# A change to a kernel

A Trainium2 kernel in Tile for eight cores. Each change is traced through the code before it is run; then its result is given, and at the end why.

## The inputs

From the reference program:

~~~python
kernel_name = 'mk_prb_d1_jaxref_r8_709e4a'
_drawn_inputs = setup_float32
def setup_float32(seed: int=0):
    np.random.seed(seed)
    _w = jnp.asarray
    def _L0_attn_setup():
        import jax, jax.numpy as jnp
        import numpy as np
        B, S, D = (4, 256, 256)
        H, HD = (16, 128)
        key = jax.random.key(0)
        ks = jax.random.split(key, 5)
        sd = 1.0 / np.sqrt(D)
        return {'hidden_states': jax.random.normal(ks[0], (B, S, D), dtype=jnp.float32), 'Wq': jax.random.uniform(ks[1], (D, H * HD), jnp.float32, -sd, sd), 'Wk': jax.random.uniform(ks[2], (D, H * HD), jnp.float32, -sd, sd), 'Wv': jax.random.uniform(ks[3], (D, H * HD), jnp.float32, -sd, sd), 'Wo': jax.random.uniform(ks[4], (H * HD, D), jnp.float32, -sd, sd)}
    _L0_attn_in = _L0_attn_setup()
    def _L0_ffn_setup():
        import jax, jax.numpy as jnp
        import numpy as np
        HID = 256
        INTER = 1024
        NEXP = 8
        TOPK = 2
        EPS = 1e-05
        def _mock_fused_moe(x, selected_experts, routing_weights, expert_weight):
            y = jnp.einsum('bsh,hd->bsd', x, expert_weight)
            scale = routing_weights.sum(axis=-1, keepdims=True)
            return y * scale
        key = jax.random.key(0)
        ks = jax.random.split(key, 6)
        s = lambda fan_in: 1.0 / np.sqrt(fan_in)
        return {'hidden_states': jax.random.normal(ks[0], (4, 512, HID), dtype=jnp.float32), 'gate_w': jax.random.uniform(ks[1], (HID, NEXP), jnp.float32, -s(HID), s(HID)), 'up_w': jax.random.uniform(ks[2], (HID, INTER), jnp.float32, -s(HID), s(HID)), 'down_w': jax.random.uniform(ks[3], (INTER, HID), jnp.float32, -s(INTER), s(INTER)), 'expert_weight': jax.random.normal(ks[4], (HID, HID), dtype=jnp.float32), 'ln_gamma': jnp.ones((HID,), jnp.float32), 'ln_beta': jnp.zeros((HID,), jnp.float32)}
    _L0_ffn_in = _L0_ffn_setup()
    _d = {'L0_attn_hidden_states': _L0_attn_in['hidden_states'], 'L0_attn_Wq': _L0_attn_in['Wq'], 'L0_attn_Wk': _L0_attn_in['Wk'], 'L0_attn_Wv': _L0_attn_in['Wv'], 'L0_attn_Wo': _L0_attn_in['Wo'], 'L0_ffn_gate_w': _L0_ffn_in['gate_w'], 'L0_ffn_up_w': _L0_ffn_in['up_w'], 'L0_ffn_down_w': _L0_ffn_in['down_w'], 'L0_ffn_expert_weight': _L0_ffn_in['expert_weight'], 'L0_ffn_ln_gamma': _L0_ffn_in['ln_gamma'], 'L0_ffn_ln_beta': _L0_ffn_in['ln_beta']}
    _x0 = _d['L0_attn_hidden_states']
    _d['L0_attn_hidden_states'] = jax.random.normal(jax.random.fold_in(jax.random.key(0), 1), (4, 1024, 256), dtype=_x0.dtype)
    del _x0
    return _d
def setup_float32(seed=0):
    import zlib
    import numpy as np
    out = dict(_drawn_inputs(seed))
    spreads = {'L0_ffn_ln_gamma': (1.0, 0.2), 'L0_ffn_ln_beta': (0.0, 0.1)}
    factors = {}
    for name, (base, spread) in spreads.items():
        noise = np.random.default_rng([zlib.crc32(name.encode()), seed]).standard_normal(out[name].shape)
        drawn = base * np.exp(spread * noise) if base else spread * noise
        out[name] = jnp.asarray(drawn.astype(out[name].dtype))
    for name, factor in factors.items():
        out[name] = (out[name] * factor).astype(out[name].dtype)
    return out
def setup_inputs():
    return {k: jnp.asarray(v).astype(jnp.bfloat16) for k, v in setup_float32(0).items()}
~~~

## The kernel

This version passes the check below.

~~~python
from contextlib import ExitStack
import concourse.bass as bass
from concourse import mybir
from concourse.libnrt import (
    PhysicalAddress,
    get_dma_mask_from_physical,
    logical_to_physical_core_id,
)
BF = mybir.dt.bfloat16
F32 = mybir.dt.float32
ACTF = mybir.ActivationFunctionType
ALU = mybir.AluOpType
POOL = mybir.EngineType.Pool
PE = mybir.EngineType.PE
DVE = mybir.EngineType.DVE
ACT = mybir.EngineType.Activation
S = 1024
NT = 8
D = 256
NH = 8
HD = 128
CH = 512
SCALE = HD ** -0.5
EPS = 1e-5
ALL = [list(range(8))]
def input_shard_spec():
    return {
        "L0_attn_hidden_states": (("core_a", "core_b"), None, None),
        "L0_attn_Wq": (None, "hbm"),
        "L0_attn_Wk": (None, "hbm"),
        "L0_attn_Wv": (None, "hbm"),
        "L0_attn_Wo": ("hbm", None),
    }
def rank0_phys(arm):
    lg, node = arm.logical, arm.node_id_4
    return logical_to_physical_core_id(lg % 128 - lg % 8, node & 1, trn_type="TRN2")
def send_to_rank0(tc, cc, sem, slot_ap, part):
    for arm in tc.SwitchCoreId([POOL]):
        target = rank0_phys(arm)
        pa = PhysicalAddress.from_phys(target)
        cc.remote_dma(
            slot_ap(arm.logical % 8), part, remote_sem=sem, pid=pa.pnc,
            routing_id=arm.pa.rid, dma_engine_mask=get_dma_mask_from_physical(arm.pa.phys, target),
        )
def wait_on_rank0(tc, cc, sem, recv):
    for arm in tc.SwitchCoreId([POOL]):
        if arm.logical % 8 == 0:
            target = rank0_phys(arm)
            total = 0
            for r in range(8):
                src = logical_to_physical_core_id(arm.logical % 128 + r, arm.node_id_4 & 1, trn_type="TRN2")
                total += bin(get_dma_mask_from_physical(src, target)).count("1")
            cc.wait_inc(sem, total, acquire=[recv])
def kernel(tc, ins, outs):
    nc = tc.nc
    x = ins["L0_attn_hidden_states"]
    out = outs[0]
    wq, wk, wv, wo = (ins["L0_attn_W" + c] for c in "qkvo")
    with ExitStack() as es:
        const = es.enter_context(tc.sbuf_pool(name="const", bufs=1))
        work = es.enter_context(tc.sbuf_pool(name="work", bufs=3))
        ps = es.enter_context(tc.psum_pool(name="ps", bufs=1))
        nc.scalar.preload_act_table_set("natural_log_exp_and_others")
        xt = const.tile([128, NT, D], BF, name="xt")
        def load_x(t):
            nc.sync.dma_start(out=xt[:, t:t + 2, :], in_=x[0, t * 128:(t + 2) * 128, :].rearrange("(t p) d -> p t d", p=128))
        def weight(eng, name, w, parts=1):
            t = const.tile([128, w.shape[0] // 128, w.shape[1]], BF, name=name)
            n = w.shape[1] // parts
            for i in range(parts):
                eng.dma_start(out=t[:, :, i * n:(i + 1) * n], in_=w[:, i * n:(i + 1) * n].rearrange("(k p) n -> p k n", p=128))
            return t
        load_x(0)
        load_x(2)
        wv_s = weight(nc.sync, "wv_s", wv, 2)
        load_x(4)
        load_x(6)
        wq_s = weight(nc.sync, "wq_s", wq)
        wk_s = weight(nc.sync, "wk_s", wk)
        pid = nc.partition_id()
        half = pid % 2
        epst = const.tile([128, 1], F32, name="epst")
        nc.vector.memset(epst[:], EPS)
        warm = const.tile([128, 512], BF, name="warm")
        nc.vector.memset(warm[:], 0.0)
        ident = const.tile([128, 128], BF, name="ident")
        nc.gpsimd.memset(ident[:], 1.0)
        nc.gpsimd.affine_select(out=ident[:], in_=ident[:], pattern=[[1, 128]], compare_op=ALU.is_equal, fill=0.0, base=0, channel_multiplier=-1)
        vaug = const.tile([128, NT, NH, 130], BF, name="vaug")
        nc.gpsimd.memset(vaug[:, :, :, 128:130], 1.0)
        resf = const.tile([128, NT, 256], BF, name="resf")
        nc.gpsimd.memset(resf[:].bitcast(F32), 0.0)
        recv0 = const.tile([128, 8, 4, 256], BF, name="recv0")
        recv1 = const.tile([128, 4, 8, 256], BF, name="recv1")
        nc.gpsimd.memset(recv0[:].bitcast(F32), 0.0)
        nc.gpsimd.memset(recv1[:].bitcast(F32), 0.0)
        cc = es.enter_context(tc.collective(replica_groups=ALL, shared_outs=[recv0[:], recv1[:]], sems=5))
        xnT = const.tile([128, 2, S], BF, name="xnT")
        xfT = const.tile([128, 2, 512], BF, name="xfT")
        qT = const.tile([128, NH, S], BF, name="qT")
        kT = const.tile([128, NH, S], BF, name="kT")
        oT = const.tile([128, NH, S], BF, name="oT")
        hT = const.tile([128, 8, 512], BF, name="hT")
        part = const.tile([128, NT, 256], BF, name="part")
        def bank(tag, dt=F32, cols=512):
            bufs = {"sp": 5, "op": 2}[tag]
            return ps.tile([128, cols], dt, name=tag, tag=tag, bufs=bufs)
        tpb = ps.tile([128, 4, 256], BF, name="tpb")
        tpn = [0]
        def tslot():
            tpn[0] += 1
            return tpb[:, tpn[0] % 4, :]
        es.enter_context(tc.manual_schedule(engines={PE, POOL, DVE, ACT}))
        cols = [0]
        def mm(o, lhsT, rhs, start, stop):
            nc.tensor.matmul(o, lhsT=lhsT, rhs=rhs, start=start, stop=stop)
            cols[0] += rhs.free_size()
        def tt(o, i, idn):
            nc.tensor.transpose(o, i, idn)
            cols[0] += 128
        late = []
        def defer(n, f):
            late.append((cols[0] + n, f))
        w_ps = bank("sp")
        def rstd_of(var_ap, r):
            nc.scalar.activation(out=r, in_=var_ap, func=ACTF.Ln, bias=epst[:])
            nc.scalar.activation(out=r, in_=r, func=ACTF.Exp, scale=-0.5)
        mvs = const.tile([128, NT, 2], F32, name="mvs")
        rss = const.tile([128, NT], F32, name="rss")
        def stats(t):
            st = work.tile([128, 6], F32, name="st", bufs=8)
            nc.vector.bn_stats(out=st[:], in_=xt[:, t, :])
            return lambda: nc.vector.bn_aggr(out=mvs[:, t, :], in_=st[:])
        def rstd(t, n):
            rstd_of(mvs[:, t:t + n, 1], rss[:, t:t + n])
        def apply(t):
            xn = work.tile([128, D], BF, name="xn", bufs=8)
            nc.vector.tensor_scalar(out=xn[:], in0=xt[:, t, :], scalar1=mvs[:, t, 0:1], scalar2=rss[:, t:t + 1], op0=ALU.subtract, op1=ALU.mult)
            return xn
        def ln_tr(t, xn):
            pt = tslot()
            for k in range(2):
                tt(pt[:, k * 128:(k + 1) * 128], xn[:, k * 128:(k + 1) * 128], ident[:])
            nc.vector.tensor_copy(out=xnT[:, :, t * 128:(t + 1) * 128], in_=pt.rearrange("p (k q) -> p k q", k=2))
        def proj_qk(w_s, dst, h, c, eng):
            p = bank("sp")
            for k in range(2):
                mm(p[:], lhsT=w_s[:, k, h * 128:(h + 1) * 128], rhs=xnT[:, k, c * CH:(c + 1) * CH], start=k == 0, stop=k == 1)
            eng(out=dst[:, h, c * CH:(c + 1) * CH], in_=p[:])
        def proj_v(t, g, eng=None):
            p = bank("sp")
            for k in range(2):
                mm(p[:], lhsT=xnT[:, k, t * 128:(t + 1) * 128], rhs=wv_s[:, k, g * 512:(g + 1) * 512], start=k == 0, stop=k == 1)
            (eng or nc.scalar.copy)(out=vaug[:, t, g * 4:(g + 1) * 4, 0:128], in_=p[:].rearrange("p (h d) -> p h d", h=4))
        def score_groups(c):
            d = 4 * c
            return [[(j, 0)] for j in range(d)] + [[(d, 0)], [(d + 1, 1), (d + 3, 3)], [(d + 2, 2)]]
        def scores(h, c, g, blocks):
            sp = bank("sp")
            pt = work.tile([128, CH], BF, name="pt", tag="pt", bufs=16)
            o = 0
            for (j, q0) in g:
                w = CH - q0 * 128
                mm(sp[:, o:o + w], lhsT=kT[:, h, j * 128:(j + 1) * 128], rhs=qT[:, h, c * CH + q0 * 128:(c + 1) * CH], start=True, stop=True)
                for q in range(q0, 4):
                    blocks[j, q] = pt[:, o + (q - q0) * 128:o + (q - q0 + 1) * 128]
                o += w
            nc.scalar.activation(out=pt[:, 0:o], in_=sp[:, 0:o], func=ACTF.Exp, scale=SCALE)
            for (j, q0) in g:
                if j >= 4 * c:
                    b = blocks[j, q0]
                    nc.gpsimd.affine_select(out=b, in_=b, pattern=[[1, 128]], compare_op=ALU.is_ge, fill=0.0, base=0, channel_multiplier=-1)
        opt = {}
        def pv(h, c, q, blocks):
            if q % 2 == 0:
                opt[h, c] = bank("op")
            op = opt[h, c][:].rearrange("p (i n) -> p i n", i=2)
            for j in range(4 * c + q + 1):
                mm(op[:, q % 2, 0:129], lhsT=blocks[j, q], rhs=vaug[:, j, h, 0:129], start=j == 0, stop=j == 4 * c + q)
            if q % 2 == 0:
                return
            rl = work.tile([128, 2], F32, name="rl")
            nc.vector.reciprocal(out=rl[:], in_=op[:, :, 128])
            ob = work.tile([128, 2, 128], BF, name="ob", bufs=4)
            nc.vector.tensor_tensor(out=ob[:], in0=op[:, :, 0:128], in1=rl[:].unsqueeze(2).broadcast_to([128, 2, 128]), op=ALU.mult)
            def tr():
                tp = tslot()
                for i in range(2):
                    tt(tp[:, i * 128:(i + 1) * 128], ob[:, i, :], ident[:])
                q0 = (4 * c + q - 1) * 128
                nc.vector.tensor_copy(out=oT[:, h, q0:q0 + 256], in_=tp)
            defer(2600, tr)
        def ffn_in(c):
            nc.vector.tensor_copy(out=xfT[:, :, c * 256:(c + 1) * 256], in_=xnT[:, :, bass.ds(c * 512 + half * 256, 256)])
        def ffn_up(c, m0):
            cs = slice(c * 256, (c + 1) * 256)
            p = bank("sp")
            for i in range(2):
                m = m0 + i
                for k in range(2):
                    mm(p[:, i * 256:(i + 1) * 256], lhsT=up_s[:, k, m * 128:(m + 1) * 128], rhs=xfT[:, k, cs], start=k == 0, stop=k == 1)
            r = work.tile([128, 512], BF, name="relu")
            nc.scalar.activation(out=r[:], in_=p[:], func=ACTF.Relu)
            r3 = r[:].rearrange("p (i n) -> p i n", i=2)
            nc.vector.tensor_tensor(out=hT[:, m0:m0 + 2, cs], in0=r3, in1=r3, op=ALU.mult)
        moes = {}
        def ffn_moe(t):
            p = bank("sp")
            for k in range(2):
                mm(p[:, 0:264], lhsT=xfT[:, k, t * 128:(t + 1) * 128], rhs=eg_s[:, k, :], start=k == 0, stop=k == 1)
            top = work.tile([128, 8], F32, name="top")
            nc.vector.max(out=top[:], in_=p[:, 256:264])
            sc = work.tile([128, 1], F32, name="sc")
            nc.vector.tensor_tensor(out=sc[:], in0=top[:, 0:1], in1=top[:, 1:2], op=ALU.add)
            moes[t] = work.tile([128, 256], F32, name="moe", bufs=4)
            nc.scalar.activation(out=moes[t][:], in_=p[:, 0:256], func=ACTF.Copy, scale=sc[:])
        def ffn_down(t):
            p = bank("sp")
            for m in range(8):
                mm(p[:, 0:256], lhsT=hT[:, m, t * 128:(t + 1) * 128], rhs=dn_s[:, m, :], start=m == 0, stop=m == 7)
            y = work.tile([128, 256], F32, name="y")
            nc.vector.tensor_tensor(out=y[:], in0=p[:, 0:256], in1=moes[t][:], op=ALU.add)
            st = work.tile([128, 6], F32, name="st2")
            mv = work.tile([128, 2], F32, name="mv2")
            nc.vector.bn_stats(out=st[:], in_=y[:])
            nc.vector.bn_aggr(out=mv[:], in_=st[:])
            r = work.tile([128, 1], F32, name="rs1")
            def norm():
                nc.vector.tensor_scalar(out=y[:], in0=y[:], scalar1=mv[:, 0:1], scalar2=r[:], op0=ALU.subtract, op1=ALU.mult)
                nc.gpsimd.tensor_tensor(out=y[:], in0=y[:], in1=gam[:], op=ALU.mult)
                nc.gpsimd.tensor_tensor(out=y[:], in0=y[:], in1=bet[:], op=ALU.add)
            defer(1500, lambda: rstd_of(mv[:, 1:2], r[:]))
            defer(2500, norm)
            defer(9000, lambda: nc.vector.tensor_tensor(out=resf[:, bass.ds((t // 2) * 4 + half * 2 + t % 2, 1), :], in0=y[:].unsqueeze(1), in1=xf[:, t:t + 1, :], op=ALU.add))
        wop = {}
        def wo_tile(t, hs, tag="sp"):
            if 0 in hs:
                wop[t] = bank(tag)
            for h in hs:
                mm(wop[t][:, 0:256], lhsT=oT[:, h, t * 128:(t + 1) * 128], rhs=wo_s[:, h, :], start=h == 0, stop=h == NH - 1)
            if NH - 1 in hs:
                nc.vector.tensor_tensor(out=part[:, t, :], in0=wop[t][:, 0:256], in1=resf[:, t, :], op=ALU.add)
        def out_tiles(t0, n, eng):
            for t in range(t0, t0 + n):
                o = work.tile([128, 4, 256], BF, name="fin", bufs=4)
                r = recv0[:, :, t, :] if t < 4 else recv1[:, t - 4, :, :]
                r = r.rearrange("p (b s) d -> p b s d", s=2)
                eng.tensor_tensor(out=o[:], in0=r[:, :, 0, :], in1=r[:, :, 1, :], op=ALU.add)
                nc.sync.dma_start(out=out[:, t * 128:(t + 1) * 128, :].rearrange("b p d -> p b d"), in_=o[:])
        def run(atom):
            atom()
            for e in list(late):
                if e[0] <= cols[0]:
                    late.remove(e)
                    e[1]()
        def flush():
            while late:
                late.pop(0)[1]()
        def mix(ss, os):
            done = 0
            for i, s in enumerate(ss):
                run(s)
                upto = (i + 1) * len(os) // len(ss)
                for o in os[done:upto]:
                    run(o)
                done = upto
        def merge(a, b):
            r, done = [], 0
            for i, o in enumerate(a):
                r.append(o)
                upto = (i + 1) * len(b) // len(a)
                r += b[done:upto]
                done = upto
            return r + b[done:]
        vcopy, acopy = nc.vector.tensor_copy, nc.scalar.copy
        P = lambda f, *a: (lambda: f(*a))
        def warm_up(n):
            for _ in range(n):
                nc.tensor.matmul(w_ps[:], lhsT=warm[:, 0:128], rhs=warm[:], start=True, stop=True)
        warm_up(8)
        g0, g1 = stats(0), stats(1)
        g0()
        g1()
        rstd(0, 2)
        g2 = stats(2)
        xn = [apply(0), apply(1)]
        ln_tr(0, xn[0])
        warm_up(1)
        ln_tr(1, xn[1])
        g3 = stats(3)
        g2()
        g3()
        rstd(2, 2)
        xn += [apply(2), apply(3)]
        proj_v(0, 0)
        proj_v(0, 1)
        ln_tr(2, xn[2])
        proj_v(1, 0)
        proj_v(1, 1)
        ln_tr(3, xn[3])
        eg_s = const.tile([128, 2, 264], BF, name="eg_s")
        nc.sync.dma_start(out=eg_s[:, :, 0:256], in_=ins["L0_ffn_expert_weight"][:, :].rearrange("(k p) n -> p k n", p=128))
        nc.sync.dma_start(out=eg_s[:, :, 256:264], in_=ins["L0_ffn_gate_w"][:, :].rearrange("(k p) n -> p k n", p=128))
        up_s = weight(nc.sync, "up_s", ins["L0_ffn_up_w"])
        dn_s = weight(nc.sync, "dn_s", ins["L0_ffn_down_w"])
        gam = const.tile([128, 256], BF, name="gam")
        bet = const.tile([128, 256], BF, name="bet")
        nc.sync.dma_start(out=gam[:], in_=ins["L0_ffn_ln_gamma"][:].partition_broadcast(128))
        nc.sync.dma_start(out=bet[:], in_=ins["L0_ffn_ln_beta"][:].partition_broadcast(128))
        wo_s = weight(nc.sync, "wo_s", wo)
        xf = const.tile([128, 4, D], BF, name="xf")
        for c in range(2):
            nc.sync.dma_start(
                out=xf[:, 2 * c:2 * c + 2, :],
                in_=x[0, bass.ds(c * 512 + half * 256, 256), :].rearrange("(t p) d -> p t d", p=128),
            )
        proj_v(2, 0)
        proj_v(2, 1)
        gs = [stats(t) for t in range(4, 8)]
        for g in gs:
            g()
        rstd(4, 4)
        xn += [apply(t) for t in range(4, 8)]
        proj_v(3, 0)
        proj_v(3, 1)
        proj_qk(wq_s, qT, 0, 0, vcopy)
        proj_qk(wk_s, kT, 0, 0, acopy)
        prev = None
        fill = [P(ln_tr, 4, xn[4]), P(ln_tr, 5, xn[5]), P(ln_tr, 6, xn[6]), P(ln_tr, 7, xn[7])]
        ffn_in(0)
        f2 = [P(ffn_up, 0, 0), P(ffn_up, 0, 2), P(ffn_up, 0, 4), P(ffn_up, 0, 6), P(ffn_moe, 0), P(ffn_moe, 1), P(ffn_down, 0), P(ffn_down, 1)]
        f3 = [P(proj_v, t, g) for t in range(4, 8) for g in range(2)]
        fill += [a for ab in zip(f3, f2) for a in ab]
        per = -(-len(fill) // NH)
        for h in range(NH):
            blocks = {}
            ss = [P(scores, h, 0, g, blocks) for g in score_groups(0)]
            nh, ncn = (h + 1, 0) if h + 1 < NH else (0, 1)
            os = [P(proj_qk, wq_s, qT, nh, ncn, vcopy), P(proj_qk, wk_s, kT, nh, ncn, acopy)]
            os += fill[h * per:(h + 1) * per]
            mix(ss, merge(os, [P(pv, h - 1, 0, q, prev) for q in range(4)] if h else []))
            prev = blocks
        ffn_in(1)
        fills = {
            2: [P(wo_tile, t, range(NH)) for t in range(0, 2)],
            3: [P(wo_tile, t, range(NH)) for t in range(2, 4)] + [lambda: send_to_rank0(tc, cc, cc.sems[0], lambda r: recv0[:, r, :, :], part[:, 0:4, :])],
            4: [P(ffn_up, 1, 0), P(ffn_up, 1, 2)],
            5: [P(ffn_up, 1, 4), P(ffn_up, 1, 6)],
            6: [P(ffn_moe, 2), P(ffn_moe, 3), P(ffn_down, 2), P(ffn_down, 3)],
        }
        fills[5] += [lambda: wait_on_rank0(tc, cc, cc.sems[0], recv0[:])]
        fills[6] = [P(out_tiles, 0, 1, nc.vector), P(ffn_moe, 2), P(ffn_moe, 3), P(out_tiles, 1, 1, nc.vector), P(ffn_down, 2), P(ffn_down, 3)]
        fills[7] = [P(out_tiles, 2, 1, nc.vector), P(out_tiles, 3, 1, nc.vector)]
        pc = (NH - 1, 0)
        for h in range(NH):
            blocks = {}
            ss = [P(scores, h, 1, g, blocks) for g in score_groups(1)]
            os = []
            if h + 1 < NH:
                os += [P(proj_qk, wq_s, qT, h + 1, 1, vcopy), P(proj_qk, wk_s, kT, h + 1, 1, vcopy)]
            os += fills.get(h, [])
            mix(ss, merge(os, [P(pv, pc[0], pc[1], q, prev) for q in range(4)]))
            prev, pc = blocks, (h, 1)
        L = range(NH - 1)
        for q in range(4):
            run(P(pv, NH - 1, 1, q, prev))
        for t in range(4, 8):
            run(P(wo_tile, t, L))
        flush()
        for t in range(4, 8):
            wo_tile(t, [NH - 1])
        for t in range(4, 8):
            send_to_rank0(tc, cc, cc.sems[t - 3], lambda r: recv1[:, t - 4, r, :], part[:, t, :])
        for t in range(4, 8):
            wait_on_rank0(tc, cc, cc.sems[t - 3], recv1[:, t - 4, :, :])
            out_tiles(t, 1, nc.vector)
~~~

## The check

Each version is built for the chip and then run in the instruction-level simulator with its race detector on. The run must end, and the outputs must be finite and agree with the reference within bounds. A version can fail by a data race, a semaphore race, a deadlock, NaN or inf, wrong values, a read of memory that it has not written, or a refusal by the build. The simulator fills memory that was never written with NaN and refuses most reads of bytes that still belong to an earlier tile. Tile gives a tile its slot at its first write; tiles of one tag take their slots in the order in which the code first writes them, while other ready work may be reordered; a deadlock over slots is found when the kernel is built.

## Change 1, to the kernel above

~~~diff
--- before.py
+++ after.py
@@ -22,6 +22,7 @@
 CH = 512
 SCALE = HD ** -0.5
 EPS = 1e-5
+CHUNKS = [(0, 4), (4, 2), (6, 2)]
 ALL = [list(range(8))]
 def input_shard_spec():
     return {
@@ -34,7 +35,7 @@
 def rank0_phys(arm):
     lg, node = arm.logical, arm.node_id_4
     return logical_to_physical_core_id(lg % 128 - lg % 8, node & 1, trn_type="TRN2")
-def send_to_rank0(tc, cc, sem, slot_ap, part):
+def send_to_rank0(tc, cc, sem, recv, slot_ap, part):
     for arm in tc.SwitchCoreId([POOL]):
         target = rank0_phys(arm)
         pa = PhysicalAddress.from_phys(target)
@@ -42,10 +43,7 @@
             slot_ap(arm.logical % 8), part, remote_sem=sem, pid=pa.pnc,
             routing_id=arm.pa.rid, dma_engine_mask=get_dma_mask_from_physical(arm.pa.phys, target),
         )
-def wait_on_rank0(tc, cc, sem, recv):
-    for arm in tc.SwitchCoreId([POOL]):
         if arm.logical % 8 == 0:
-            target = rank0_phys(arm)
             total = 0
             for r in range(8):
                 src = logical_to_physical_core_id(arm.logical % 128 + r, arm.node_id_4 & 1, trn_type="TRN2")
@@ -92,8 +90,6 @@
         nc.gpsimd.memset(resf[:].bitcast(F32), 0.0)
         recv0 = const.tile([128, 8, 4, 256], BF, name="recv0")
         recv1 = const.tile([128, 4, 8, 256], BF, name="recv1")
-        nc.gpsimd.memset(recv0[:].bitcast(F32), 0.0)
-        nc.gpsimd.memset(recv1[:].bitcast(F32), 0.0)
         cc = es.enter_context(tc.collective(replica_groups=ALL, shared_outs=[recv0[:], recv1[:]], sems=5))
         xnT = const.tile([128, 2, S], BF, name="xnT")
         xfT = const.tile([128, 2, 512], BF, name="xfT")
@@ -153,30 +149,41 @@
                 mm(p[:], lhsT=xnT[:, k, t * 128:(t + 1) * 128], rhs=wv_s[:, k, g * 512:(g + 1) * 512], start=k == 0, stop=k == 1)
             (eng or nc.scalar.copy)(out=vaug[:, t, g * 4:(g + 1) * 4, 0:128], in_=p[:].rearrange("p (h d) -> p h d", h=4))
         def score_groups(c):
-            d = 4 * c
-            return [[(j, 0)] for j in range(d)] + [[(d, 0)], [(d + 1, 1), (d + 3, 3)], [(d + 2, 2)]]
+            t0, n = CHUNKS[c]
+            todo = [(j, max(j - t0, 0)) for j in range(t0 + n)]
+            groups = []
+            while todo:
+                g, room = [], 4
+                for b in list(todo):
+                    if n - b[1] <= room:
+                        room -= n - b[1]
+                        g.append(b)
+                        todo.remove(b)
+                groups.append(g)
+            return groups
         def scores(h, c, g, blocks):
+            t0, n = CHUNKS[c]
             sp = bank("sp")
-            pt = work.tile([128, CH], BF, name="pt", tag="pt", bufs=16)
+            pt = work.tile([128, 512], BF, name="pt", tag="pt", bufs=16)
             o = 0
             for (j, q0) in g:
-                w = CH - q0 * 128
-                mm(sp[:, o:o + w], lhsT=kT[:, h, j * 128:(j + 1) * 128], rhs=qT[:, h, c * CH + q0 * 128:(c + 1) * CH], start=True, stop=True)
-                for q in range(q0, 4):
-                    blocks[j, q] = pt[:, o + (q - q0) * 128:o + (q - q0 + 1) * 128]
+                w = (n - q0) * 128
+                mm(sp[:, o:o + w], lhsT=kT[:, h, j * 128:(j + 1) * 128], rhs=qT[:, h, (t0 + q0) * 128:(t0 + n) * 128], start=True, stop=True)
+                for q in range(q0, n):
+                    blocks[j, t0 + q] = pt[:, o + (q - q0) * 128:o + (q - q0 + 1) * 128]
                 o += w
             nc.scalar.activation(out=pt[:, 0:o], in_=sp[:, 0:o], func=ACTF.Exp, scale=SCALE)
             for (j, q0) in g:
-                if j >= 4 * c:
-                    b = blocks[j, q0]
+                if j >= t0:
+                    b = blocks[j, j]
                     nc.gpsimd.affine_select(out=b, in_=b, pattern=[[1, 128]], compare_op=ALU.is_ge, fill=0.0, base=0, channel_multiplier=-1)
         opt = {}
-        def pv(h, c, q, blocks):
+        def pv(h, q, blocks):
             if q % 2 == 0:
-                opt[h, c] = bank("op")
-            op = opt[h, c][:].rearrange("p (i n) -> p i n", i=2)
-            for j in range(4 * c + q + 1):
-                mm(op[:, q % 2, 0:129], lhsT=blocks[j, q], rhs=vaug[:, j, h, 0:129], start=j == 0, stop=j == 4 * c + q)
+                opt[h] = bank("op")
+            op = opt[h][:].rearrange("p (i n) -> p i n", i=2)
+            for j in range(q + 1):
+                mm(op[:, q % 2, 0:129], lhsT=blocks[j, q], rhs=vaug[:, j, h, 0:129], start=j == 0, stop=j == q)
             if q % 2 == 0:
                 return
             rl = work.tile([128, 2], F32, name="rl")
@@ -187,8 +194,7 @@
                 tp = tslot()
                 for i in range(2):
                     tt(tp[:, i * 128:(i + 1) * 128], ob[:, i, :], ident[:])
-                q0 = (4 * c + q - 1) * 128
-                nc.vector.tensor_copy(out=oT[:, h, q0:q0 + 256], in_=tp)
+                nc.vector.tensor_copy(out=oT[:, h, (q - 1) * 128:(q + 1) * 128], in_=tp)
             defer(2600, tr)
         def ffn_in(c):
             nc.vector.tensor_copy(out=xfT[:, :, c * 256:(c + 1) * 256], in_=xnT[:, :, bass.ds(c * 512 + half * 256, 256)])
@@ -240,13 +246,14 @@
                 mm(wop[t][:, 0:256], lhsT=oT[:, h, t * 128:(t + 1) * 128], rhs=wo_s[:, h, :], start=h == 0, stop=h == NH - 1)
             if NH - 1 in hs:
                 nc.vector.tensor_tensor(out=part[:, t, :], in0=wop[t][:, 0:256], in1=resf[:, t, :], op=ALU.add)
-        def out_tiles(t0, n, eng):
-            for t in range(t0, t0 + n):
-                o = work.tile([128, 4, 256], BF, name="fin", bufs=4)
+        def out_tile(t):
+            with tc.If(pid == 0):
                 r = recv0[:, :, t, :] if t < 4 else recv1[:, t - 4, :, :]
                 r = r.rearrange("p (b s) d -> p b s d", s=2)
-                eng.tensor_tensor(out=o[:], in0=r[:, :, 0, :], in1=r[:, :, 1, :], op=ALU.add)
-                nc.sync.dma_start(out=out[:, t * 128:(t + 1) * 128, :].rearrange("b p d -> p b d"), in_=o[:])
+                for b in (0, 2):
+                    o = work.tile([128, 2, 256], BF, name="fin", bufs=4)
+                    nc.vector.tensor_tensor(out=o[:], in0=r[:, b:b + 2, 0, :], in1=r[:, b:b + 2, 1, :], op=ALU.add)
+                    nc.sync.dma_start(out=out[b:b + 2, t * 128:(t + 1) * 128, :].rearrange("b p d -> p b d"), in_=o[:])
         def run(atom):
             atom()
             for e in list(late):
@@ -265,6 +272,8 @@
                     run(o)
                 done = upto
         def merge(a, b):
+            if not a:
+                return b
             r, done = [], 0
             for i, o in enumerate(a):
                 r.append(o)
@@ -325,52 +334,57 @@
         proj_v(3, 1)
         proj_qk(wq_s, qT, 0, 0, vcopy)
         proj_qk(wk_s, kT, 0, 0, acopy)
-        prev = None
-        fill = [P(ln_tr, 4, xn[4]), P(ln_tr, 5, xn[5]), P(ln_tr, 6, xn[6]), P(ln_tr, 7, xn[7])]
-        ffn_in(0)
+        def send(k):
+            if k == 0:
+                send_to_rank0(tc, cc, cc.sems[0], recv0[:], lambda r: recv0[:, r, :, :], part[:, 0:4, :])
+            else:
+                t = k + 3
+                send_to_rank0(tc, cc, cc.sems[k], recv1[:, t - 4, :, :], lambda r: recv1[:, t - 4, r, :], part[:, t, :])
+        fill = [P(ln_tr, t, xn[t]) for t in range(4, 8)]
         f2 = [P(ffn_up, 0, 0), P(ffn_up, 0, 2), P(ffn_up, 0, 4), P(ffn_up, 0, 6), P(ffn_moe, 0), P(ffn_moe, 1), P(ffn_down, 0), P(ffn_down, 1)]
         f3 = [P(proj_v, t, g) for t in range(4, 8) for g in range(2)]
         fill += [a for ab in zip(f3, f2) for a in ab]
-        per = -(-len(fill) // NH)
+        fills = {}
+        for i, f in enumerate(fill):
+            fills.setdefault((0, i * NH // len(fill)), []).append(f)
         for h in range(NH):
-            blocks = {}
-            ss = [P(scores, h, 0, g, blocks) for g in score_groups(0)]
-            nh, ncn = (h + 1, 0) if h + 1 < NH else (0, 1)
-            os = [P(proj_qk, wq_s, qT, nh, ncn, vcopy), P(proj_qk, wk_s, kT, nh, ncn, acopy)]
-            os += fill[h * per:(h + 1) * per]
-            mix(ss, merge(os, [P(pv, h - 1, 0, q, prev) for q in range(4)] if h else []))
-            prev = blocks
-        ffn_in(1)
-        fills = {
-            2: [P(wo_tile, t, range(NH)) for t in range(0, 2)],
-            3: [P(wo_tile, t, range(NH)) for t in range(2, 4)] + [lambda: send_to_rank0(tc, cc, cc.sems[0], lambda r: recv0[:, r, :, :], part[:, 0:4, :])],
-            4: [P(ffn_up, 1, 0), P(ffn_up, 1, 2)],
-            5: [P(ffn_up, 1, 4), P(ffn_up, 1, 6)],
-            6: [P(ffn_moe, 2), P(ffn_moe, 3), P(ffn_down, 2), P(ffn_down, 3)],
-        }
-        fills[5] += [lambda: wait_on_rank0(tc, cc, cc.sems[0], recv0[:])]
-        fills[6] = [P(out_tiles, 0, 1, nc.vector), P(ffn_moe, 2), P(ffn_moe, 3), P(out_tiles, 1, 1, nc.vector), P(ffn_down, 2), P(ffn_down, 3)]
-        fills[7] = [P(out_tiles, 2, 1, nc.vector), P(out_tiles, 3, 1, nc.vector)]
-        pc = (NH - 1, 0)
-        for h in range(NH):
-            blocks = {}
-            ss = [P(scores, h, 1, g, blocks) for g in score_groups(1)]
-            os = []
+            c = 0 if h + 1 < NH else 1
+            fills.setdefault((0, h), []).insert(0, P(proj_qk, wq_s, qT, (h + 1) % NH, c, vcopy))
+            fills[0, h].insert(2, P(proj_qk, wk_s, kT, (h + 1) % NH, c, acopy))
             if h + 1 < NH:
-                os += [P(proj_qk, wq_s, qT, h + 1, 1, vcopy), P(proj_qk, wk_s, kT, h + 1, 1, vcopy)]
-            os += fills.get(h, [])
-            mix(ss, merge(os, [P(pv, pc[0], pc[1], q, prev) for q in range(4)]))
-            prev, pc = blocks, (h, 1)
+                fills[1, h] = [P(proj_qk, wq_s, qT, h + 1, 1, vcopy), P(proj_qk, wk_s, kT, h + 1, 1, acopy)]
+        for i in range(4):
+            fills[1, 2 + i].append(P(wo_tile, i, range(NH)))
+        fills[1, 6] += [P(ffn_in, 1), P(send, 0)]
+        fills[1, 7] = [P(ffn_up, 1, 0), P(ffn_up, 1, 2)]
+        fills[2, 0] = [P(ffn_up, 1, 4), P(ffn_up, 1, 6)]
+        fills[2, 1] = [P(ffn_moe, 2), P(ffn_moe, 3)]
+        fills[2, 2] = [P(ffn_down, 2), P(ffn_down, 3)]
+        fills[2, 3] = [P(out_tile, 0), P(wo_tile, 4, range(NH)), P(out_tile, 1)]
+        fills[2, 4] = [P(out_tile, 2), P(wo_tile, 5, range(NH)), P(out_tile, 3)]
+        fills[2, 5] = [P(send, 1), P(send, 2)]
+        ffn_in(0)
+        prev = None
+        for c, (t0, n) in enumerate(CHUNKS):
+            for h in range(NH):
+                blocks = {}
+                ss = [P(scores, h, c, g, blocks) for g in score_groups(c)]
+                pvs = []
+                if prev:
+                    pvs = [P(pv, prev[0], q, prev[2]) for q in range(*prev[1])]
+                mix(ss, merge(fills.get((c, h), []), pvs))
+                prev = (h, (t0, t0 + n), blocks)
+        for q in range(*prev[1]):
+            run(P(pv, NH - 1, q, prev[2]))
         L = range(NH - 1)
-        for q in range(4):
-            run(P(pv, NH - 1, 1, q, prev))
-        for t in range(4, 8):
+        for t in (6, 7):
             run(P(wo_tile, t, L))
         flush()
-        for t in range(4, 8):
+        for t in (6, 7):
             wo_tile(t, [NH - 1])
-        for t in range(4, 8):
-            send_to_rank0(tc, cc, cc.sems[t - 3], lambda r: recv1[:, t - 4, r, :], part[:, t, :])
-        for t in range(4, 8):
-            wait_on_rank0(tc, cc, cc.sems[t - 3], recv1[:, t - 4, :, :])
-            out_tiles(t, 1, nc.vector)
+        out_tile(4)
+        out_tile(5)
+        send(3)
+        send(4)
+        out_tile(6)
+        out_tile(7)
~~~

### Trace

**1. The diff, hunk by hunk.**
- `CHUNKS = [(0, 4), (4, 2), (6, 2)]`: queries in three chunks of tiles.
- `send_to_rank0` absorbs the wait; `sems[0..4]` on POOL.
- The memsets of `recv0` and `recv1` go.
- `score_groups`, `scores`, `pv` use chunk bounds; `sp`, `op` banks, tag `pt`, `blocks[j, t0 + q]`, `opt[h]`.
- The write of `oT` uses absolute q.
- `out_tile` runs under `tc.If(pid == 0)`; `fin` becomes [128, 2, 256].
- `merge` returns `b` for an empty `a`.
- The main loop places `ffn_*`, `wo_tile`, `send` and `out_tile` through a dictionary `fills`; tiles 4 and 5 now get their `wo_tile` inside the loop.

**2. Combined send and wait.** Can POOL of core 0 wait for ever? It issues its own `remote_dma`, then `wait_inc` under `arm.logical % 8 == 0`. The other seven cores have no `wait_inc`, so their sends need none of core 0's data. Each semaphore k is used once, by `send(k)`, and `total` still sums the mask bits over eight sources. No cycle appears.

**3. Removed memsets.** Who writes `recv0` before `out_tile(0)` reads it? Eight ranks write `recv0[:, r, :, :]`, r = 0..7, all of it; `wait_inc(sem, total, acquire=[recv])` precedes the read at (2,3), since `send(0)` is in (1,6). For `recv1`, `send(k)` uses index k-1 in 0..3, and `t` is local to the call, so the lambda is right. Other cores skip the read under `tc.If(pid == 0)`. How the builder places a shared tile without an earlier local write is not in the printed lines.

**4. Score groups.** Chunk 0 (n=4): widths 4,3,2,1 give [(0,0)], [(1,1),(3,3)], [(2,2)]. Chunk 1: j=0..4 have width 2, j=5 has width 1: [0,1], [2,3], [4,5]. Chunk 2: [0,1], [2,3], [4,5], [6,7]. No group exceeds 512 columns, one bank. The diagonal block is `blocks[j, j]`, with `q0 = j - t0`, so that key exists. Each matmul in a bank is a whole group by itself with `start=True`, on disjoint columns, so clearing bits harms nothing, as the Trainium skill's PSUM page states that data is kept.

**5. pv.** q runs 0..3, 4..5, 6..7; each even q takes a new bank, and the odd q shares it. For q=4, j=0..4 and `blocks[j,4]` all exist; for q=7, j=0..7 do. The odd group's `start=True` comes after the even group has ended. `oT[:, h, (q-1)*128:(q+1)*128]` matches the former index.

**6. Projections and values.** `fill` has 20 entries, with entry i in head i*8//20. `ln_tr` 4..6 go to head 0 and `ln_tr` 7 to head 1; `proj_qk` of chunk 1 is first called at (0,7), after all four. `proj_v(7,1)` is entry 18, head 7, before chunk 1. `fills[1,h]` projects head h+1. `ffn_up` is at entries 5, 7, 9, 11 and `ffn_down(0)`, `ffn_down(1)` at 17, 19, so `hT` is whole in time.

**7. Is `resf` written before `wo_tile` reads it, tiles 0 to 3?** `ffn_down` does `defer(9000, ...)` to write `resf[(t // 2) * 4 + half * 2 + t % 2]`, and `wo_tile` adds `resf[:, t, :]` when head 7 is in `hs`. The dependency follows code order, so the deferred call must be traced first. `ffn_down(1)` sits near the end of (0,7). Head (1,0) costs 1408 score + 1290 pv + 2048 projection columns; (1,1) costs 1408 + 1419 + 2048. Their sum is 9621 before transposes, above 9000, before `wo_tile(0)` at (1,2) and `wo_tile(1)` at (1,3). This part is in time.

**8. The same question for tiles 4 and 5.** `ffn_down(2)` and `ffn_down(3)` are in (2,2), `wo_tile(4)` in (2,3). Head (2,2): four score groups; `merge` gives down2, pv6, down3, pv7; `mix` gives s0, down2, s1, pv6, s2, down3, s3, pv7. Let C be `cols[0]` at the end of down2's matmuls; its `resf` write is due at C+9000. Then:
- s1 512, pv6 7*129 = 903, s2 512, down3 8*256 = 2048, s3 256+128 = 384, pv7 8*129 = 1032: 5391.
- One deferred `tr`, 256, from the pv7 of (2,1): 5647.
- Head (2,3): merge gives out0, wo4, pv6, out1, pv7; five over four groups, so s0, out0, s1, wo4. s0 and s1 add 1024: 6671.

At `wo_tile(4)` the count is C+6671, below C+9000. Even its own 2048 columns leave it at C+8719. So `part[:, 4, :]` adds `resf[:, 4, :]` before the write to it is traced. For `half == 0`, index 4 is exactly what t=2 writes: (2//2)*4 + 0 + 0.

**9. What is read instead?** `nc.gpsimd.memset(resf[:].bitcast(F32), 0.0)` wrote zeros, so the read is of written memory and is finite. The later write of `resf` only becomes a write after a read, which Tile orders; no race follows. `send(1)` in (2,5) ships `part[:, 4, :]` without its residual and feed-forward term, and nothing adds it later: `part` is not computed again for t=4.

**10. Tile 5.** From the end of down3: s3 384, pv7 1032, all of (2,3) 1920 + 1935 + 2048 = 5903, then s0 and s1 of (2,4) 1024: 8343, plus one `tr` 256: 8599. This is below 9000 too, so row 5 for `half == 0` (t=3) is also read as zero. Rows 6 and 7, written where `half` is 1, are read after `flush()`, so they are right.

**11. Size of the error.** Output rows 512 to 767 of every batch lose x + LayerNorm(ffn), terms of order 1, in a kernel whose attention part is far smaller in spread. No bound for agreement would cover this.

**12. Remaining places.** `fin` has bufs=4, and two smaller tiles per call fit the same budget. `y` has bufs=3: the fourth, for t=3, needs the release of t=0's, whose last read was traced long before. `out_tile` uses DVE on SBUF and an SP DMA, both legal. Whether `tc.If` inside a manual schedule is accepted cannot be seen from the printed lines.

**13. Weighing.** The counts in steps 8 and 10 are fixed at trace time, so the missing term occurs on every schedule. The only earlier candidates are refusals by the builder over `tc.If` or the shared tiles, which no printed line supports. The forecast is finite but wrong values in output tiles 4 and 5.

Verdict before the run: it gives wrong values (chance of passing: 4 in 100).

### Result

The version read memory that it had not written, or went out of bounds.

~~~text
concourse.bass_interp.WorkerFailure: Worker process crashed during simulation: 3 (exit code 1), 7 (exit code 1)
Worker 3 raised RuntimeError: Attempt to read data for sbuf tensor oT_143 (id: 21) accessed memory that's uninitialized
(The other workers' errors are in this exception's `raised`, and on stderr.)
~~~

## Trying a fix

The message says that worker 3 read part of `oT` that was never written; the tile name `oT_143` fixes no slice. In (2,7) `mix` runs pv7 of head 6 last, so its `tr` is due 2600 columns later. The tail adds only pv(7,6) 903 and pv(7,7) 1032, 1935 in all, before `wo_tile(6, L)` reads head 6. Four calls gave 3354 before; the new tail loop set this off. A repair must take head 6 after `flush()`: ending `L` one head earlier does this and leaves head 7's delay alone. Head 5's `tr` is traced after s3 of (2,7). Steps 8 and 10 show the same slip at `defer(9000, ...)`: rows 4 and 5 of `resf` need a delay below 6671 and 8343, yet above norm's 2500.

~~~diff
--- before.py
+++ after.py
@@ -238,5 +238,5 @@
             defer(1500, lambda: rstd_of(mv[:, 1:2], r[:]))
             defer(2500, norm)
-            defer(9000, lambda: nc.vector.tensor_tensor(out=resf[:, bass.ds((t // 2) * 4 + half * 2 + t % 2, 1), :], in0=y[:].unsqueeze(1), in1=xf[:, t:t + 1, :], op=ALU.add))
+            defer(5000, lambda: nc.vector.tensor_tensor(out=resf[:, bass.ds((t // 2) * 4 + half * 2 + t % 2, 1), :], in0=y[:].unsqueeze(1), in1=xf[:, t:t + 1, :], op=ALU.add))
         wop = {}
         def wo_tile(t, hs, tag="sp"):
@@ -377,10 +377,10 @@
         for q in range(*prev[1]):
             run(P(pv, NH - 1, q, prev[2]))
-        L = range(NH - 1)
+        L = range(NH - 2)
         for t in (6, 7):
             run(P(wo_tile, t, L))
         flush()
         for t in (6, 7):
-            wo_tile(t, [NH - 1])
+            wo_tile(t, [NH - 2, NH - 1])
         out_tile(4)
         out_tile(5)
~~~

Before the flush `wo_tile` now reads only heads 0 to 5, all transposed by then; heads 6 and 7 follow it in the same open bank. At 5000 columns each `resf` write is traced after its normalisation and before `wo_tile` reads the row. No tile or bank is added. What remains is a fault that the crash hid, in the reads under `tc.If` or in the receive tiles without memsets. The counts leave room, so a pass is likely. Chance of passing: 82 in 100.

The patched version passed the check.

The pass confirms that the run reads no unwritten part of `oT` and that the outputs agree; the shorter `resf` delay was not tested alone, and the patched version was not run on a chip. The patch cures both orders. It gives up head 6's products for tiles 6 and 7 ahead of `flush()`, and 4000 columns of delay. The text before the patch says that row 5 needs a delay "below" 8343; with the one `tr` of step 10 the limit is 8599. It also says that a repair "must" take head 6 after `flush()`, but that is only one repair: a delay of at most 1935 columns for `tr` would also trace it before `wo_tile(6, L)`. Both delays still rest on counts, so a later move of work needs a recount.

## Why change 1 failed

The rule comes from the code: `defer` only stores a function, and a deferred writer exists for Tile once it is traced. Tile can therefore order it only after a reader traced earlier, never ahead of it. For `oT`, the four `pv` calls in the first kernel's tail protected these lines. The same rule holds for the second fault, the rows of `resf`: there, head 7 of `wo_tile` for tiles 4 to 7 came after `flush()`, which traces every deferred entry first. A chip would be harmed (not run): tile 6 sums whatever the unwritten bytes of `oT` hold, and nothing recomputes it. For t = 7 the `tr` is already traced, because the 1792 columns of `wo_tile(6, L)` bring the count past its due point.

The trace in hindsight. The missed place is the tail: no step counted columns before `run(P(wo_tile, t, L))`. Step 5 closed `oT` on its index alone ("matches the former index") and ignored `defer(2600, tr)`, although steps 7, 8 and 10 did that count for `resf`.

Step 13 is therefore wrong that only builder refusals could come earlier: the simulator stops at an unwritten read, before outputs are compared. Its forecast of finite values, wrong only in output tiles 4 and 5, also misses tile 6.

Step 2 treats `cc.wait_inc` as something POOL could wait in; by default it executes nothing, and here this core's later accesses to the `acquire` buffer, and the end of the kernel, wait.

The `resf` fault of steps 8 and 10 recounts correctly (6671 and 8599, both under 9000), but the failing run stopped before the outputs were compared, so it does not show its effect. The patched version lacks it: with `defer(5000, ...)` the writes are traced before those reads. Step 11's size of the error was not run.

To carry over. When a change shortens or moves work in code that delays writers by a count of matmul columns, recount every delayed writer against each of its readers, the tail after the last loop included. A matching index does not show that the write was traced before the read.
